# A change to a kernel

A Trainium2 kernel in raw Bass. Each change is traced through the code before it is run; then its result is given, and at the end why.

## The inputs

From the reference program:

~~~python
kernel_name = 'mk_recurrent_d2_jaxref_r8_e56ce1'
~~~

The reference program's inputs, by name, type and shape:

~~~text
L0_attn_x: float32 [4, 512, 128]
L0_attn_Wq: float32 [128, 128]
L0_attn_Wk: float32 [128, 128]
L0_attn_Wv: float32 [128, 128]
L0_attn_Wo: float32 [128, 128]
L0_attn_bo: float32 [128]
L0_attn_lambda_q1: float32 [8]
L0_attn_lambda_k1: float32 [8]
L0_attn_lambda_q2: float32 [8]
L0_attn_lambda_k2: float32 [8]
L0_attn_delta_gain: float32 [8]
L0_attn_cos_head_delta: float32 [8]
L0_attn_cos_logit_scale_raw: float32 []
L0_attn_subln_weight: float32 [16]
L0_ffn_Wqkv: float32 [384, 128]
L0_ffn_bqkv: float32 [384]
L0_ffn_Wo: float32 [128, 128]
L0_ffn_bo: float32 [128]
L0_ffn_g1: float32 [128]
L0_ffn_be1: float32 [128]
L0_ffn_g2: float32 [128]
L0_ffn_be2: float32 [128]
L0_ffn_Wg: float32 [8, 128]
L0_ffn_W1: float32 [8, 128, 512]
L0_ffn_b1: float32 [8, 512]
L0_ffn_W2: float32 [8, 512, 128]
L0_ffn_b2: float32 [8, 128]
L1_attn_in_proj_w: float32 [4, 512, 128]
L1_attn_conv_w: float32 [4, 256, 4]
L1_attn_conv_b: float32 [4, 256]
L1_attn_x_proj_w: float32 [4, 40, 256]
L1_attn_dt_proj_w: float32 [4, 256, 8]
L1_attn_dt_proj_b: float32 [4, 256]
L1_attn_A_log: float32 [4, 256, 16]
L1_attn_D: float32 [4, 256]
L1_attn_out_proj_w: float32 [4, 128, 256]
L1_ffn_router_w: float32 [8, 128]
L1_ffn_rg: float32 [8, 128, 512]
L1_ffn_ru: float32 [8, 128, 512]
L1_ffn_rd: float32 [8, 512, 128]
L1_ffn_sg: float32 [128, 1024]
L1_ffn_su: float32 [128, 1024]
L1_ffn_sd: float32 [1024, 128]
~~~

## The kernel

This version passes the check below. Parts that the changes do not touch are left out, as marked.

~~~python
import concourse.bass as bass
from concourse import mybir
from contextlib import ExitStack
fp32 = mybir.dt.float32
bf16 = mybir.dt.bfloat16
u32 = mybir.dt.uint32
ALU = mybir.AluOpType
ACT = mybir.ActivationFunctionType
AX = mybir.AxisListType
P = 128
B, N, D = 4, 512, 128
T = B * N
# ... lines 13 to 17 left out
    def __init__(self, engine, semaphore, start=0):
        self.engine, self.semaphore, self.done = engine, semaphore, start
    def __call__(self, instruction, then=None):
# ... lines 21 to 32 left out
def build_stages(nc, A, out):
    keep = ExitStack()
    with keep:
        def sb(stack, name, shape, dtype=fp32):
            return stack.enter_context(nc.sbuf_tensor(name, shape, dtype))
# ... lines 38 to 56 left out
        with keep0:
# ... lines 58 to 90 left out
            with st1:
# ... lines 92 to 137 left out
                with nc.Block() as block:
# ... lines 139 to 321 left out
                    def _(pool):
# ... lines 323 to 356 left out
                        for v in range(16):
                            weigh_values(v)
                            if v in (4, 6, 9, 12):
                                take_low_q((4, 6, 9, 12).index(v))
                    @block.scalar
                    def _(act):
# ... lines 363 to 390 left out
                        def norm_y(b):
                            act.wait_ge(s_yf, b + 1)
                            for t in range(4 * b, 4 * b + 4):
                                last = nc.scalar.activation(Y1[:, t, :], Y1[:, t, :], ACT.Identity, bias=off[:, t:t + 1], scale=rstd[:, t:t + 1])
# ... lines 395 to 544 left out
            with st2:
# ... lines 546 to 580 left out
                sem = lambda name: st2.enter_context(nc.semaphore(name))
# ... lines 582 to 597 left out
                with nc.Block() as block:
                    @block.sync
                    def _(sp):
# ... lines 601 to 626 left out
                        def turn(q, more):
                            for k in range(PER):
                                if more or k + AHEAD < PER:
# ... lines 630 to 634 left out
                                if k in (4, 5) and more:
# ... lines 636 to 645 left out
                    def _(pool):
# ... lines 647 to 682 left out
                        def turn(q, more):
                            for k in range(PER):
                                if k == PER // 2 and more:
                                    next_head(q, 0)
                                if more or k + AHEAD < PER:
                                    pool.wait_ge(s_dn, blk(q, k + 1))
                                    gather_weights(q, q * PER + (k + AHEAD), k % 2, k + AHEAD)
                            if more:
# ... lines 691 to 695 left out
                    def _(pe):
# ... lines 697 to 738 left out
                        def weigh(q, u, pair):
# ... lines 740 to 744 left out
                            for m in range(2):
                                for s in range(2):
                                    j = 2 * s + m
                                    mb = 2 * pair + m
                                    last = nc.tensor.matmul(bank_pv[32 * j:32 * j + 32, :], vh[i][:, 4 * b + mb, :], ex[:, u % 2, mb, s, :],
                                                            start=(pair == 0), stop=(pair == 1), tile_position=(0, 32 * j), skip_group_check=True)
# ... lines 751 to 937 left out
            with st3:
# ... lines 939 to 955 left out
                sem = lambda name: st3.enter_context(nc.semaphore(name))
# ... lines 957 to 963 left out
                with nc.Block() as block:
# ... lines 965 to 983 left out
                    def _(act):
                        def normed(b, dst, src, r, o, turn):
                            act.wait_ge(s_fac, 4 * turn + b + 1)
                            for t in range(4 * b, 4 * b + 4):
                                last = nc.scalar.activation(dst[:, t, :], src[:, t, :], ACT.Identity, bias=o[:, t:t + 1], scale=r[:, t:t + 1])
# ... lines 989 to 1100 left out
        with st4:
# ... lines 1102 to 1145 left out
            sem = lambda name: st4.enter_context(nc.semaphore(name))
# ... lines 1147 to 1157 left out
            with nc.Block() as block:
                @block.sync
                def _(sp):
# ... lines 1161 to 1198 left out
                    def turn(q, more):
                        for i in range(2):
                            if more:
# ... lines 1202 to 1260 left out
                def _(pe):
                    for s in (s_gu, s_od, s_tp, s_gu8, s_ed):
                        pe.sem_inc(s, LEAD)
                    mm = nc.tensor.matmul
                    pe.wait_ge(s_wr, 16 * 2)
                    for t in range(NT):
                        last = mm(r_bank[:, NE * t:NE * t + NE], XT[:, t // 4, P * (t % 4):P * (t % 4) + P], w_r[:, :], start=True, stop=True)
                    last.then_inc(s_lg4, 1)
                    pe.wait_ge(s_w4, 16 * 3)
                    def shared(c, fs):
                        for f in fs:
                            pe.wait_ge(s_hd, at(c, 8, f - 1))
                            mm(g_bank[f % 2][:, :], w_sg[:, P * f:P * f + P], XT[:, bass.ds(c, 1), :], start=True, stop=True)
                            mm(u_bank[f % 2][:, :], w_su[:, P * f:P * f + P], XT[:, bass.ds(c, 1), :], start=True, stop=True).then_inc(s_gu, 1)
                    def shared_down(c):
                        pe.wait_ge(s_hd, at(c, 8, 8))
                        pe.wait_ge(s_oc, at(c, 1, 0))
                        for t in range(4):
                            for f in range(8):
                                last = mm(o_bank[:, t, :], hid[:, 0, f, P * t:P * t + P], w_sd[:, f, :], start=(f == 0), stop=(f == 7))
# ... lines 1281 to 1284 left out
                    mm(x_bank[:, 0:P], below[:, :], sel[:, :, :].rearrange("p t e -> p (t e)"), start=True, stop=False)
                    mm(x_bank[:, 0:P], ones[:, :], cum[0][:, 0:NT, :].rearrange("p t e -> p (t e)"), start=False, stop=True).then_inc(s_rk, 1)
# ... lines 1287 to 1302 left out
                    def gate_up(q, i, f):
# ... lines 1304 to 1307 left out
                        mm(g_bank[f % 2][:, 0:CAP], w_rg[i][:, P * f:P * f + P], xgT[:, i, :], start=True, stop=True)
                        mm(u_bank[f % 2][:, 0:CAP], w_ru[i][:, P * f:P * f + P], xgT[:, i, :], start=True, stop=True).then_inc(s_gu8, 1)
                    def experts(q, more):
                        for i in range(2):
# ... lines 1312 to 1315 left out
                            elif more:
# ... lines 1317 to 1321 left out
                            elif more:
# ... lines 1323 to 1325 left out
                            for k in range(3):
                                r = min(P, CAP - P * k)
                                for f in range(4):
                                    last = mm(e_bank[0:r, k, :], hid[:, i, f, P * k:P * k + r], w_rd[i][:, f, :], start=(f == 0), stop=(f == 3))
# ... lines 1330 to 1336 left out
                def _(act):
# ... lines 1338 to 1367 left out
                    def experts(q, more):
                        for i in range(2):
# ... lines 1370 to 1373 left out
                            elif more:
# ... lines 1375 to 1379 left out
                            elif more:
# ... lines 1381 to 1464 left out
                        for i in range(2):
                            n = lambda per, k: at(q, 2 * per, i * per + k)
                            def take_homes():
                                dve.wait_ge(s_xg[i], q * 48 + 48)
                                dve.wait_ge(s_home, n(1, -1))
                                nc.vector.tensor_copy(part_of[:, i, :], xg[i][:, :, D + 1])
                                nc.vector.tensor_scalar(to_f[:, i, :], xg[i][:, :, D], -1.0, TOP, ALU.mult, ALU.add).then_inc(s_turned4, 1)
                                dve.wait_ge(s_turned4, q * 2 + (i + 1))
                                nc.vector.tensor_copy(to_u[i][:, :], to_f[:, i, :]).then_inc(s_to, 1)
                            for f in range(4):
                                if f == 2:
                                    take_homes()
                                dve.wait_ge(s_si8, n(4, f + 1))
                                if f == 0:
                                    dve.wait_ge(s_ed, n(1, -1))
                                TT(hid[:, i, f, 0:CAP], sil[:, f % 2, 0:CAP], u_bank[f % 2][:, 0:CAP], ALU.mult).then_inc(s_hd8, 1)
        keepx.close()
        st5 = ExitStack()
        with st5:
            UN = 32
            DR, HR, MR, GROUPS = 8, 8, 12, 4
            y_bank = [st5.enter_context(nc.psum_tensor(f"y_bank{i}", [P, 512], fp32)) for i in range(2)]
            dbx = [st5.enter_context(nc.psum_tensor(f"dbx{i}", [P, 512], fp32)) for i in range(3)]
            slots = st5.enter_context(nc.psum_tensor("slots", [P, 3, 512], fp32))
            slot = [slots[:, i, :] for i in range(3)]
            x_slot = [slot[1], slot[0]]
# ... lines 1491 to 1497 stand in the diff
            d_all = sb(st5, "d_all", [P, 4, 2])
            d_cur = sb(st5, "d_cur", [P, 2])
            d_diag = eo4[:, 0, 0:2, :]
            a_all = sb(st5, "a_all", [P, 4, UN])
            a_cur = sb(st5, "a_cur", [P, UN])
            fold = sb(st5, "fold_sb", [P, 32])
            dtr = sb(st5, "dtr", [P, 2, 8, 512])
            scaled = sb(st5, "scaled", [P, 3, 4, 8, 4, 32])
            Cc = sb(st5, "Cc", [P, 4, 512])
            BT = sb(st5, "BT", [P, 2, 4, 16])
            xc = sb(st5, "xc", [P, 2, 2, 512])
            du = sb(st5, "du", [P, 2, 512])
# ... lines 1510 to 1516 stand in the diff
            spread = hcm[:, MR - 1, :].rearrange("p (j c) -> p j c", c=P)
            back = dtr[:, 1, :, :].rearrange("p (i a) (t d) -> p i (a t) d", i=2, d=D)
            sem = lambda name: st5.enter_context(nc.semaphore(name))
            s_cst, s_wpre, s_wpost, s_wz, s_zero = map(sem, ("consts5", "pre_weights", "post_weights", "z_weights", "w_dt_cleared"))
            s_xi, s_z, s_xp, s_btp, s_dtp, s_dup, s_op = map(sem, ("xi_in_psum", "z_in_psum", "xproj_in_psum", "bT_in_psum", "dt_in_psum", "duT_in_psum", "out_in_psum"))
            s_xc, s_zs, s_dbc, s_dut, s_bt, s_ab, s_ln, s_out = map(sem, ("xc_ready", "zs_ready", "dbc_ready", "duT_ready", "bT_ready", "abs_and_exp_ready", "softplus_log", "x_of_layer"))
            s_ac, s_dd = map(sem, ("a_negated_and_of_layer", "d_diag_ready"))
            s_dt, s_dtc, s_dun, s_yv = map(sem, ("dt_in_psum_ready", "dt_copied", "du_ready", "yv_ready"))
            s_k = [sem(f"scaled_by_b{k}") for k in range(GROUPS)]
            s_bx, s_dec, s_sc, s_hc, s_ys, s_fm = map(sem, ("dbx_in_psum", "decay_ready", "scan_done", "hc_ready", "y_started", "hcm_folded"))
            s_bst, s_dst, s_cb = sem("bc_stored"), sem("dt_stored"), [sem(f"c_spread{k}") for k in range(GROUPS)]
            s_dtr = [sem(f"dt_spread{i}") for i in range(2)]
            s_gz, s_fin, s_turn, s_dsp, s_dcp = map(sem, ("ones_ready5", "mixture_steps", "turns_taken", "first_dt_spread", "first_dtr_ready"))
            s_gath = sem("shares_loaded")
            s_g6, s_t6, s_r6, s_x6 = map(sem, ("gate_ready", "s_by_token", "x_steps", "x_loaded"))
            s_o6 = sem("out_stored")
            x_last = dtr[:, 0, 0:4, :].rearrange("p a (t d) -> p (a t) d", d=D)
            turn_slot = (1, 0, 1, 0)
            units = [(p // 8, p % 8) for p in range(UN)]
            buffer_of = lambda l, n, k: (4 * (4 * l + n) + k) % 3
            ring_of = lambda l, b, p: (UN * (4 * l + b) + p) % MR
            at = lambda l, n, per, k: l * (4 * per) + (per * n + k)
            by_parity = lambda l, n, per: l * (2 * per) + per * (n // 2 + 1)
            def wait(engine, semaphore, value):
                if not (isinstance(value, int) and value <= 0):
                    engine.wait_ge(semaphore, value)
# ... lines 1543 to 1546 left out
            more = lambda l, n: not (l == 3 and n >= 4)
            hc_after = [p // 2 * 2 + 2 for p in range(UN)]
            with nc.Block() as block:
                @block.sync
                def _(sp):
# ... lines 1552 to 1559 left out
                    def load_pre(l):
# ... lines 1561 to 1563 left out
                        for r, columns in ((0, slice(0, P)), (64, slice(P, 2 * P))):
                            sp.dma_start(w_dt[r:r + 8, columns], one(A["w_dt"])[:, :, columns].rearrange("o p e -> p (o e)")).then_inc(s_wpre, 16)
                        for r, h in ((40, 0), (72, 1)):
                            sp.dma_start(w_dt[r:r + 1, P * h:P * h + P].rearrange("o (h p) -> o h p", p=P), one(A["pre_cols"])[:, :, 2 + h:3 + h].rearrange("o p h -> o h p"), allow_slow_non_contiguous=True).then_inc(s_wpre, 16)
# ... lines 1568 to 1570 left out
                    def store_bc(l, n):
                        turn(s_dbc, at(l, n, 1, 1))
                        sp.dma_start(bc_dram[n % 2], dbc[8:40, :]).then_inc(s_bst, 16)
# ... lines 1574 to 1589 left out
                    def step(l, b):
# ... lines 1591 to 1593 left out
                        if not more(l, b + 1):
# ... lines 1595 to 1604 left out
                        if b == 2 and l < 3:
                            turn(s_dtp, at(l, 3, 2, 2))
# ... lines 1607 to 1640 left out
                        sp.wait_ge(s_dtr[i], 64 * (7 + i))
                    sp.wait_ge(s_wz, 16 * 3)
                    sp.wait_ge(s_wpre, 112 * 4)
                @block.gpsimd
                def _(pool):
                    nc.gpsimd.memset(w_dt[:, :], 0.0).then_inc(s_zero, 1)
                    nc.gpsimd.memset(w_xp[:, :, :], 0.0).then_inc(s_zero, 1)
                    for i in range(2):
                        for k in range(3):
                            n = min(P, CAP - P * k)
                            nc.gpsimd.indirect_dma_start(mix_dram[:, :], bass.IndirectOffsetOnAxis(ap=to_u[i][0:n, k:k + 1], axis=0), eo4[0:n, i, k, :], None,
                                                         bounds_check=2 * T - 1, oob_is_err=False).then_inc(s_eh, 16)
                    def scale_by_b(l, n, k, x):
                        j, kk = x % 4, x // 4
                        if x % 8 == 0:
                            wait(pool, s_bx, at(l, n - 1, UN, 8 * k + 16))
                            pool.wait_ge(s_bt, at(l, n, 1, 1))
                            pool.wait_ge(s_dut, at(l, n, 1, 1))
                        nc.gpsimd.tensor_scalar(scaled[:, buffer_of(l, n, k), kk, :, j, :], duT[:, n % 2, kk, :].rearrange("p (g c) -> p g c", c=32),
                                                BT[:, n % 2, kk, 4 * k + j:4 * k + j + 1], 1.0, ALU.mult, ALU.mult).then_inc(s_k[k], 1)
                    def weigh(l, b, p):
                        k, g = units[p]
                        pool.wait_ge(s_sc, at(l, b, UN, p + 1))
                        if g % 4 == 1:
                            wait(pool, s_fm, at(l, b, 8, p // 4 - 2))
                        if g == 1:
                            pool.wait_ge(s_cb[k], at(l, b, 64, 64))
# ... lines 1668 to 1674 stand in the diff
                            if first(l, b) and p in (1, 3):
                                for x in range(4 * p - 4, 4 * p + 4):
                                    scale_by_b(l, b, 1, x)
                            elif first(l, b) and p in (5, 7):
                                for x in range(2 * p - 10, 2 * p - 6):
                                    scale_by_b(l, b, 2, x)
                            elif p in own_scales and not first(l, b):
                                k, some = own_scales[p]
                                for x in some:
                                    scale_by_b(l, b, k, x)
                            if p >= 23 and more(l, b + 1):
                                k, some = (1, (p - 23, p - 22)) if p < 31 else (2, (0, 1))
                                for x in some:
                                    scale_by_b(l, b + 1, k, x)
                    pool.wait_ge(s_bt, 1)
                    pool.wait_ge(s_dut, 1)
                    for x in range(10, 16):
                        scale_by_b(0, 0, 0, x)
                    for b in range(4):
                        step(0, b)
                    for l in range(1, 4):
                        for b in range(4):
                            step(l, b)
                @block.tensor
                def _(pe):
                    mm = nc.tensor.matmul
                    def xi(l, n, h, taps, dst=x_slot):
                        if taps[0] == 0:
                            if h == 1:
                                if layer(l, n) == 0:
                                    pe.wait_ge(s_wc, 16)
                                else:
                                    pe.wait_ge(s_win, 128 + 16 * layer(l, n))
                                if n >= 4:
                                    pe.wait_ge(s_out, at(l, n - 4, 1, 1))
                                else:
                                    wait(pe, s_out, at(l, n, 1, 1) - 4)
                                if dst is x_slot and not first(l, n):
                                    wait(pe, s_dtc, at(l, n - 1, 1, 2))
                            elif dst is x_slot:
                                wait(pe, s_dut, at(l, n, 1, 0))
                                wait(pe, s_k[0], at(l, n, 16, -8))
                        for d in taps:
                            last = mm(dst[h][:, d:512], w_tap[:, 3 - d, P * h:P * h + P], XT[:, n % 4, 0:512 - d], start=(d == 0), stop=(d == 3))
                        if taps[-1] == 3:
                            last.then_inc(s_xi, 1)
                    def z(l, n, h):
                        wait(pe, s_wz, layer(l, n) * 16)
                        pe.wait_ge(s_dut, at(l, n, 1, 1))
                        if h == 1:
                            pe.wait_ge(s_k[0], at(l, n, 16, 16))
                            wait(pe, s_out, at(l, n, 1, -1))
                        elif not first(l, n) and more(l, n + 1):
                            pe.wait_ge(s_xc, at(l, n + 1, 2, 1))
                        e = 256 + P * h
                        mm(slot[2 * h][:, :], w_in[:, e:e + P], XT[:, n % 4, :], start=True, stop=True).then_inc(s_z, 1)
                    def x_proj(l, n, h):
                        if h == 0:
                            if not first(l, n):
                                pe.wait_ge(s_zs, at(l, n - 1, 1, 1))
                            pe.wait_ge(s_xc, at(l, n, 2, 2))
                            pe.wait_ge(s_wpre, layer(l, n) * 112 + 112)
                        last = mm(slot[2][0:73, :], w_xp[:, h, :], xc[:, n % 2, h, :], start=(h == 0), stop=(h == 1))
                        if h == 1:
                            last.then_inc(s_xp, 1)
                    def turn_b(l, n):
                        pe.wait_ge(s_dbc, at(l, n, 1, 1))
                        for kk in range(4):
                            last = nc.tensor.transpose(slot[2][:, 40 * kk:40 * kk + 40], dbc[0:40, P * kk:P * kk + P], ident[0:40, 0:40])
                        last.then_inc(s_btp, 1)
# ... lines 1745 to 1751 stand in the diff
                            wait(pe, s_out, at(l, n - 1, 1, 0))
                        else:
                            pe.wait_ge(s_dtc, at(l, n, 1, 2))
                        pe.wait_ge(s_dun, at(l, n, 2, 2))
                        for q in range(4):
                            kk = 2 * i + q // 2
                            last = nc.tensor.transpose(slot[1 + i][:, P * q:P * q + P], du[:, q % 2, P * kk:P * kk + P], ident[:, :])
                        last.then_inc(s_dup, 1)
                    def out_proj(l, b, h):
                        if h == 0:
                            if more(l, b + 2):
                                pe.wait_ge(s_bt, at(l, b, 1, 3))
                            elif b == 2:
                                pe.wait_ge(s_zs, at(l, 3, 1, 1))
                            wait(pe, s_out, at(l, b, 1, 0))
                            pe.wait_ge(s_yv, at(l, b, 2, 2))
                            pe.wait_ge(s_wpost, l * 16 + (0 if b < 0 else 16))
                        last = mm(slot[2][:, :], w_out[:, h, :], zs[:, b % 2, h, :], start=(h == 0), stop=(h == 1))
                        if h == 1:
                            last.then_inc(s_op, 1)
                    def input_of(l, b, p):
                        k, g = units[p]
                        if g == 0:
                            pe.wait_ge(s_k[k], at(l, b, 16, 16))
                        if first(l, b) and p == 0:
                            pe.wait_ge(s_dcp, 8)
# ... lines 1778 to 1781 left out
                    def start_y(l, b, h):
# ... lines 1783 to 1785 left out
                        for q in range(4):
                            c = slice(32 * q, 32 * q + 32)
                            last = mm(y_bank[h][c, :], d_diag[:, h, c], xc[:, b % 2, h, :], start=True, stop=False, tile_position=(0, 32 * q), skip_group_check=True)
                        last.then_inc(s_ys, 1)
                    def fold_quad(l, b, k, h):
                        p = 8 * k + 4 * h
                        pe.wait_ge(s_hc, at(l, b, UN, p + 4))
                        for q in range(4):
                            last = mm(y_bank[h][32 * q:32 * q + 32, :], fold[:, :], hcm[:, ring_of(l, b, p + q), :], start=False, stop=(k == 3), tile_position=(0, 32 * q), skip_group_check=True)
                        last.then_inc(s_fm, 1)
                    def step(l, b):
                        n = b + 1
                        for v in range(UN):
                            input_of(l, b, v)
                            if first(l, b) and v == 2:
                                xi(0, 1, 0, (2, 3), y_bank)
                                for h in (1, 0):
                                    z(0, 0, h)
                            late = 2 if first(l, b) else 0
                            if more(l, n):
                                if v == (3 if late else 0):
                                    for h in range(2):
                                        x_proj(l, n, h)
                                if v == 4 + late:
                                    dt_proj(l, n)
                                if v == (8 if late else 6):
                                    turn_b(l, n)
                                if v in (16, 18):
                                    turn_du(l, n, (v - 16) // 2)
                                if v == 29:
# ... lines 1816 to 1825 stand in the diff
                                if v == 6:
                                    fold_quad(l, b - 1, 3, 1)
                                if v in (11, 12):
                                    out_proj(l, b - 1, v - 11)
                            if v in (9, 10):
                                start_y(l, b, v - 9)
                            if v == 12:
                                fold_quad(l, b, 0, 0)
                            if v == 14:
                                fold_quad(l, b, 0, 1)
                            if v == 18:
                                fold_quad(l, b, 1, 0)
                            if v == 22:
                                fold_quad(l, b, 1, 1)
                            if v == 25:
                                fold_quad(l, b, 2, 0)
                            if v == 30:
                                fold_quad(l, b, 2, 1)
                            if l == 3 and b == 3 and v in (3, 6, 24):
                                turn_out((3, 6, 24).index(v))
                    def turn_out(b):
                        pe.wait_ge(s_out, at(3, b, 1, 1))
                        if b < 2:
                            pe.wait_ge(s_zs, at(3, 3, 1, 1))
                        else:
                            pe.wait_ge(s_r6, 2 * b - 3)
                        for t in range(4):
                            last = nc.tensor.transpose(slot[turn_slot[b]][:, P * t:P * t + P], XT[:, b, P * t:P * t + P], ident[:, :])
                        last.then_inc(s_t6, 1)
                    every = (0, 1, 2, 3)
                    for h in (1, 0):
                        xi(0, 0, h, every)
# ... lines 1858 to 1861 left out
                    xi(0, 1, 1, every, y_bank)
                    xi(0, 1, 0, (0, 1), y_bank)
# ... lines 1864 to 1866 left out
                    for g in range(8):
                        pe.wait_ge(s_dtc, g // 4 + 1)
                        wait(pe, s_dcp, g - 2)
                        mm(dbx[g % 3][:, :], spread[:, g % 4, :], dt[:, g // 4, :], start=True, stop=True).then_inc(s_dsp, 1)
                    for b in range(4):
                        step(0, b)
                    for l in range(1, 4):
                        for b in range(4):
                            step(l, b)
                    fold_quad(3, 3, 3, 0)
                    fold_quad(3, 3, 3, 1)
                    for h in range(2):
                        out_proj(3, 3, h)
                    turn_out(3)
                @block.scalar
                def _(act):
                    def silu_xi(l, n, src=x_slot):
                        act.wait_ge(s_wpre, layer(l, n) * 112 + 112)
                        wait(act, s_ys, at(l, n - 1, 2, 0))
                        for h in (1, 0):
                            act.wait_ge(s_xi, at(l, n, 2, 2 - h))
                            nc.scalar.activation(xc[:, n % 2, h, :], src[h][:, :], ACT.Silu, bias=pre_cols[:, h:h + 1]).then_inc(s_xc, 1)
                    def silu_z(l, b):
                        wait(act, s_op, at(l, b, 1, -1))
                        act.wait_ge(s_z, at(l, b, 2, 2))
                        nc.scalar.activation(zs[:, b % 2, :, :], slots[:, 0:3:2, :], ACT.Silu).then_inc(s_zs, 1)
                    def copy_dbc(l, n):
# ... lines 1894 to 1900 stand in the diff
                        nc.scalar.activation(duT[:, n % 2, :, :].rearrange("p k c -> p (k c)"), slots[:, 1:3, :].rearrange("p i c -> p (i c)"), ACT.Copy).then_inc(s_dut, 1)
                    def copy_bt(l, n):
                        wait(act, s_k[2], at(l, n - 1, 16, 0))
                        act.wait_ge(s_btp, at(l, n, 1, 1))
                        nc.scalar.activation(BT[:, n % 2, :, :], slot[2][:, 0:160].rearrange("p (k c) -> p k c", c=40)[:, :, 8:24], ACT.Copy).then_inc(s_bt, 1)
                    def abs_dt(l, n):
                        wait(act, s_dst, at(l, n - 1, 16, 0))
                        act.wait_ge(s_dtp, at(l, n, 2, 2))
                        nc.scalar.activation(dt[:, :, :], slots[:, 0:2, :], ACT.Abs).then_inc(s_ab, 1)
                    def copy_dt(l, n):
                        act.wait_ge(s_dun, at(l, n, 2, 2))
                        nc.scalar.activation(dt[:, :, :], slots[:, 0:2, :], ACT.Copy).then_inc(s_dtc, 1)
                    def copy_first_dt(h):
                        act.wait_ge(s_dun, h + 1)
                        nc.scalar.activation(dt[:, h, :], slot[h][:, :], ACT.Copy).then_inc(s_dtc, 1)
                    def exp_dt(l, n):
                        act.wait_ge(s_ab, at(l, n, 2, 1))
                        nc.scalar.activation(dt[:, :, :], dt[:, :, :], ACT.Exp, scale=-1.0).then_inc(s_ab, 1)
                    def log_dt(l, n):
                        act.wait_ge(s_ab, at(l, n, 2, 2))
                        nc.scalar.activation(dt[:, :, :], dt[:, :, :], ACT.Ln, bias=1.0).then_inc(s_ln, 1)
                    def copy_out(l, b):
                        act.wait_ge(s_op, at(l, b, 1, 1))
                        nc.scalar.activation(XT[:, b % 4, :], slot[2][:, :], ACT.Copy).then_inc(s_out, 1)
                    def scale_by_b(l, n, k, x):
                        j, kk = x % 4, x // 4
                        if x % 8 == 0:
                            wait(act, s_bx, at(l, n - 1, UN, 8 * k + 16))
                            act.wait_ge(s_bt, at(l, n, 1, 1))
                            act.wait_ge(s_dut, at(l, n, 1, 1))
                        nc.scalar.activation(scaled[:, buffer_of(l, n, k), kk, :, j, :], duT[:, n % 2, kk, :].rearrange("p (g c) -> p g c", c=32),
                                             ACT.Copy, scale=BT[:, n % 2, kk, 4 * k + j:4 * k + j + 1]).then_inc(s_k[k], 1)
                    def d_of_layer(l):
                        wait(act, s_ys, at(l, 0, 2, 0))
                        nc.scalar.activation(d_cur[:, :], d_all[:, bass.ds(l, 1), :].rearrange("p l h -> p (l h)"), ACT.Copy).then_inc(s_ac, 1)
                        act.wait_ge(s_ac, l * 2 + 4)
                        for h in range(2):
                            nc.scalar.activation(d_diag[:, h, :], ident[:, :], ACT.Copy, scale=d_cur[:, h:h + 1]).then_inc(s_dd, 1)
                    def a_of_layer(l):
                        wait(act, s_dec, at(l, 0, UN, 0))
                        nc.scalar.activation(a_cur[:, :], a_all[:, bass.ds(l, 1), :].rearrange("p l u -> p (l u)"), ACT.Copy).then_inc(s_ac, 1)
                        act.wait_ge(s_ac, l * 2 + 3)
                    def decay(l, b, p):
                        k, g = units[p]
                        if first(l, b):
                            act.wait_ge(s_dcp, g + 1)
                        elif p == 0:
                            act.wait_ge(s_dtr[b % 2], by_parity(l, b, 64) - 64 * (1 - b % 2))
                        wait(act, s_sc, at(l, b, UN, p - DR + 1))
                        nc.scalar.activation(dec[:, p % DR, :], dtr[:, b % 2, g, :], ACT.Exp, scale=a_cur[:, 4 * g + k:4 * g + k + 1]).then_inc(s_dec, 1)
                    def step(l, b):
                        n = b + 1
                        if b == 0 and not first(l, b):
                            a_of_layer(l)
                        for w in range(UN):
                            decay(l, b, w)
# ... lines 1957 to 1962 stand in the diff
                                silu_xi(0, 1, y_bank)
                                silu_z(0, 0)
                                act.wait_ge(s_fin, 4)
                                nc.scalar.activation(GATE[:, :, :], GATE[:, :, :], ACT.Silu).then_inc(s_g6, 1)
                                act.preload_act_table_set("natural_log_exp_and_others")
                            if b == 0 and w == 6:
                                d_of_layer(l)
# ... lines 1970 to 1982 stand in the diff
                                if w == 21:
                                    copy_dut(l, n)
                                if w >= 28:
# ... lines 1986 to 1994 stand in the diff
                                scale_by_b(l, b, k, x + 1)
                    own_scales = {5: (2, 8), 6: (2, 10), 11: (2, 12), 12: (2, 14), 13: (3, 0), 14: (3, 2), 16: (3, 4), 17: (3, 6), 19: (3, 8), 20: (3, 10), 22: (3, 12), 23: (3, 14)}
                    silu_xi(0, 0)
                    act.preload_act_table_set("natural_log_exp_and_others")
                    copy_dbc(0, 0)
                    copy_bt(0, 0)
                    abs_dt(0, 0)
                    exp_dt(0, 0)
                    log_dt(0, 0)
                    for h in range(2):
                        copy_first_dt(h)
                    act.wait_ge(s_cst, 64)
                    flat = a_all[:, :, :].rearrange("p l u -> p (l u)")
                    nc.scalar.activation(flat, flat, ACT.Exp).then_inc(s_ac, 1)
                    act.wait_ge(s_ac, 1)
                    nc.scalar.activation(flat, flat, ACT.Copy, scale=-1.0).then_inc(s_ac, 1)
                    act.wait_ge(s_ac, 2)
                    a_of_layer(0)
                    copy_dut(0, 0)
                    for x in range(10):
                        scale_by_b(0, 0, 0, x)
                    for b in range(4):
                        step(0, b)
                    for l in range(1, 4):
                        for b in range(4):
                            step(l, b)
                    copy_out(3, 3)
# ... lines 2022 to 2027 stand in the diff
                            dve.wait_ge(s_ln, at(l, n, 1, 1))
                        nc.vector.scalar_tensor_tensor(slot[h][:, :], slot[h][:, :], 0.0, dt[:, h, :], ALU.max, ALU.add).then_inc(s_dt, 1)
                    def make_du(l, n, h):
                        wait(dve, s_dup, at(l, n, 2, 0))
                        dve.wait_ge(s_dt, at(l, n, 2, h + 1))
                        dve.wait_ge(s_xc, at(l, n, 2, 2))
                        TT(du[:, h, :], slot[h][:, :], xc[:, n % 2, h, :], ALU.mult).then_inc(s_dun, 1)
                    def gate_y(l, b, h):
                        if h == 0:
                            dve.wait_ge(s_fm, at(l, b, 8, 8))
                            dve.wait_ge(s_zs, at(l, b, 1, 1))
                        TT(zs[:, b % 2, h, :], y_bank[h][:, :], zs[:, b % 2, h, :], ALU.mult).then_inc(s_yv, 1)
                    def mix(i, h):
                        dve.wait_ge(s_gath, 64)
                        if i == 1:
                            dve.wait_ge(s_fin, h + 1)
                        TT(GATE[:, 8 * h:8 * h + 8, :], GATE[:, 8 * h:8 * h + 8, :], back[:, i, 8 * h:8 * h + 8, :], ALU.add).then_inc(s_fin, 1)
                    def scale_by_b(l, n, kk):
# ... lines 2046 to 2052 stand in the diff
                           BT[:, n % 2, kk, 0:4].unsqueeze(1).unsqueeze(3).broadcast_to([P, 8, 4, 32]), ALU.mult).then_inc(s_k[0], 4)
                    def scan(l, b, p):
                        k, g = units[p]
                        dve.wait_ge(s_dec, at(l, b, UN, p + 1))
                        dve.wait_ge(s_bx, at(l, b, UN, p + 1))
                        wait(dve, s_hc, at(l, b, UN, hc_after[p - HR] if p >= HR else hc_after[p - HR + UN] - UN))
                        nc.vector.tensor_tensor_scan(hs[:, p % HR, :], dec[:, p % DR, :], dbx[bank_of[p]][:, :], 0.0, ALU.mult, ALU.add).then_inc(s_sc, 1)
                    def step(l, b):
# ... lines 2061 to 2068 stand in the diff
                                gate_out((9, 14, 29).index(u))
                            if u in (9, 10) and more(l, n):
                                make_dt(l, n, u - 9)
                            if u in (10, 11) and more(l, n):
                                make_du(l, n, u - 10)
                    def gate_out(b):
                        tl = slice(4 * b, 4 * b + 4)
                        dve.wait_ge(s_t6, b + 1)
                        dve.wait_ge(s_g6, 1)
                        TT(GATE[:, tl, :], slot[turn_slot[b]].rearrange("p (t d) -> p t d", d=D), GATE[:, tl, :], ALU.mult).then_inc(s_r6, 1)
                        dve.wait_ge(s_r6, 2 * b + 1)
                        dve.wait_ge(s_x6, 16)
                        TT(x_last[:, tl, :], x_last[:, tl, :], GATE[:, tl, :], ALU.add).then_inc(s_r6, 1)
                    for h in range(2):
                        make_dt(0, 0, h)
                        make_du(0, 0, h)
                    for i in range(2):
                        for h in range(2):
                            mix(i, h)
                    for g in range(8):
                        dve.wait_ge(s_dsp, g + 1)
                        nc.vector.tensor_copy(dtr[:, 0, g, :], dbx[g % 3][:, :]).then_inc(s_dcp, 1)
                    for b in range(4):
                        step(0, b)
                    for l in range(1, 4):
                        for b in range(4):
                            step(l, b)
# ... lines 2096 to 2098 left out
def laid_out(i):
# ... lines 2100 to 2107 left out
    a = {
# ... lines 2109 to 2122 left out
        "w_dt": wrap(t2(f("L1_attn_dt_proj_w"))),
# ... lines 2124 to 2146 left out
~~~

## The check

Each version is built for the chip and then run in the instruction-level simulator with its race detector on. The run must end, and the outputs must be finite and agree with the reference within bounds. A version can fail by a data race, a semaphore race, a deadlock, NaN or inf, wrong values, a read of memory that it has not written, or a refusal by the build. The simulator fills memory that was never written with NaN and refuses most reads of bytes that still belong to an earlier tile.

## Change 1, to the kernel above

~~~diff
--- before.py
+++ after.py
@@ -1491,7 +1491,7 @@
             dt_dram = nc.dram_tensor("dt_turn", [2, 256, 512], fp32).ap()
             bc_dram = nc.dram_tensor("bc_turn", [2, 32, 512], fp32).ap()
             w_xp = sb(st5, "w_xp", [P, 2, 73])
-            w_dt = sb(st5, "w_dt", [73, 256])
+            w_dt = sb(st5, "w_dt", [P, 256])
             one_row = sb(st5, "one_row", [73, 1])
             pre_cols = sb(st5, "pre_cols", [P, 4])
             w_out = sb(st5, "w_out", [P, 2, D])
@@ -1510,7 +1510,7 @@
             zs = sb(st5, "zs", [P, 2, 2, 512])
             dt = sb(st5, "dt", [P, 2, 512])
             duT = sb(st5, "duT", [P, 2, 4, 256])
-            dbc = sb(st5, "dbc", [73, 512])
+            dbc = sb(st5, "dbc", [P, 512])
             dec = sb(st5, "decay", [P, DR, 512])
             hs = sb(st5, "hs", [P, HR, 512])
             hcm = sb(st5, "hcm", [P, MR, 512])
@@ -1668,7 +1668,7 @@
                         r = ring_of(l, b, p)
                         nc.gpsimd.tensor_tensor(hcm[:, r - 1:r + 1, :], hs[:, p % HR - 1:p % HR + 1, :],
                                                 Cc[:, k:k + 1, :].broadcast_to([P, 2, 512]), ALU.mult).then_inc(s_hc, 2)
-                    own_scales = {1: (2, (2, 3)), 3: (2, (4, 5)), 5: (2, (6, 7))}
+                    own_scales = {1: (2, (2, 3)), 3: (2, (4, 5))}
                     def step(l, b):
                         for p in range(1, UN, 2):
                             weigh(l, b, p)
@@ -1745,7 +1745,7 @@
                     def dt_proj(l, n):
                         pe.wait_ge(s_dbc, at(l, n, 1, 1))
                         mm(slot[0][:, :], w_dt[0:64, 0:P], dbc[0:64, :], start=True, stop=True, tile_position=(0, 0)).then_inc(s_dtp, 1)
-                        mm(slot[1][:, :], w_dt[64:73, P:2 * P], dbc[64:73, :], start=True, stop=True, tile_position=(64, 0)).then_inc(s_dtp, 1)
+                        mm(slot[1][:, :], w_dt[64:P, P:2 * P], dbc[64:P, :], start=True, stop=True, tile_position=(64, 0)).then_inc(s_dtp, 1)
                     def turn_du(l, n, i):
                         if i == 1:
                             pe.wait_ge(s_bt, at(l, n, 1, 1))
@@ -1816,10 +1816,10 @@
                                     for h in (1, 0):
                                         z(l, n, h)
                             if more(l, n + 1):
-                                if v in (17, 19, 20, 22):
-                                    xi(l, n + 1, 1, ((17, 19, 20, 22).index(v),))
-                                if v in (24, 25, 26, 27):
-                                    xi(l, n + 1, 0, ((24, 25, 26, 27).index(v),))
+                                if v in (17, 19, 20, 21):
+                                    xi(l, n + 1, 1, ((17, 19, 20, 21).index(v),))
+                                if v in (23, 24, 25, 26):
+                                    xi(l, n + 1, 0, (v - 23,))
                             if not first(l, b):
                                 if v == 1:
                                     fold_quad(l, b - 1, 3, 0)
@@ -1894,7 +1894,7 @@
                         wait(act, s_bst, at(l, n, 16, 0))
                         act.wait_ge(s_gz, 1)
                         act.wait_ge(s_xp, at(l, n, 1, 1))
-                        nc.scalar.activation(dbc[:, :], slot[2][0:73, :], ACT.Identity, bias=one_row[:, 0:1]).then_inc(s_dbc, 1)
+                        nc.scalar.activation(dbc[0:73, :], slot[2][0:73, :], ACT.Identity, bias=one_row[:, 0:1]).then_inc(s_dbc, 1)
                     def copy_dut(l, n):
                         wait(act, s_k[2], at(l, n - 1, 16, 0))
                         act.wait_ge(s_dup, at(l, n, 2, 2))
@@ -1957,6 +1957,8 @@
                             if w == 1 and not first(l, b):
                                 if more(l, n):
                                     silu_xi(l, n)
+                                for x in (12, 13):
+                                    scale_by_b(l, b, 1, x)
                                 silu_z(l, b)
                                 act.preload_act_table_set("natural_log_exp_and_others")
                             if w == 5 and first(l, b):
@@ -1970,13 +1972,14 @@
                             if more(l, n):
                                 if w == (6 if first(l, b) else 3):
                                     copy_dbc(l, n)
-                                if w == (9 if first(l, b) else 7):
+                                early = 0 if first(l, b) else 1
+                                if w == 8 - early:
+                                    abs_dt(l, n)
+                                if w == 9 + early:
                                     copy_bt(l, n)
-                                if w == 8:
-                                    abs_dt(l, n)
-                                if w == 9:
+                                if w == 9 - early:
                                     exp_dt(l, n)
-                                if w == 10:
+                                if w == 10 - early:
                                     log_dt(l, n)
                                 if w == 15:
                                     copy_dt(l, n)
@@ -1986,9 +1989,12 @@
                                     scale_by_b(l, n, 1, w - 20)
                             if w == 16 and not first(l, b):
                                 copy_out(l, b - 1)
-                            if w in (2, 4) and not first(l, b):
-                                for x in (w + 10, w + 11):
+                            if w == 4 and not first(l, b):
+                                for x in (14, 15):
                                     scale_by_b(l, b, 1, x)
+                            if w == 8 and not first(l, b):
+                                for x in (6, 7):
+                                    scale_by_b(l, b, 2, x)
                             if w in own_scales:
                                 k, x = own_scales[w]
                                 scale_by_b(l, b, k, x)
@@ -2022,6 +2028,7 @@
                 @block.vector
                 def _(dve):
                     TT = nc.vector.tensor_tensor
+                    nc.vector.memset(dbc[64:P, :], 0.0)
                     TT(one_row[:, :], ident[0:73, 40:41], ident[0:73, 72:73], ALU.add).then_inc(s_gz, 1)
                     def make_dt(l, n, h):
                         if h == 0:
@@ -2046,7 +2053,7 @@
                         if kk == 0:
                             wait(dve, s_bx, at(l, n - 1, UN, 16))
                             dve.wait_ge(s_bt, at(l, n, 1, 1))
-                            dve.wait_ge(s_dut, at(l, n, 1, 1))
+                            dve.wait_ge(s_dup, at(l, n, 2, 2))
                         columns = 256 * (kk % 2)
                         TT(scaled[:, buffer_of(l, n, 0), kk, :, :, :],
                            slot[1 + kk // 2][:, columns:columns + 256].rearrange("p (g c) -> p g c", c=32).unsqueeze(2).broadcast_to([P, 8, 4, 32]),
@@ -2061,8 +2068,8 @@
                         n = b + 1
                         for u in range(UN):
                             scan(l, b, u)
-                            if u in (20, 22, 24, 26) and more(l, n):
-                                scale_by_b(l, n, (u - 20) // 2)
+                            if u in (17, 19, 21, 23) and more(l, n):
+                                scale_by_b(l, n, (u - 17) // 2)
                             if u in (7, 8) and not first(l, b):
                                 gate_y(l, b - 1, u - 7)
                             if l == 3 and b == 3 and u in (9, 14, 29):
~~~

### Trace

1. The diff, hunk by hunk:
- `w_dt` goes from 73 to 128 partitions, still 256 fp32 columns.
- `dbc` goes from 73 to 128 partitions, still 512 columns.
- Pool `own_scales` loses `5: (2, (6, 7))`, two increments of `s_k[2]`.
- The second `dt_proj` matmul contracts partitions 64..127 instead of 64..72, into `slot[1]`.
- `xi` taps move: h=1 to v 17, 19, 20, 21; h=0 (`slot[1]`) to v 23..26.
- `copy_dbc` names `dbc[0:73, :]`.
- ACT issues k=1, x=12,13 at w=1 before `silu_z`.
- For non-first steps `abs_dt`, `exp_dt`, `log_dt` move to w 7, 8, 9 and `copy_bt` to w 10.
- ACT issues k=1, x=14,15 at w=4, and k=2, x=6,7 at w=8.
- DVE adds a `memset` of `dbc[64:P]`.
- DVE `scale_by_b` waits on `s_dup` instead of `s_dut`, and runs at u 17, 19, 21, 23.

2. Widened operands. Could rows 73..127 be unwritten? Pool runs `memset(w_dt[:, :], 0.0)`, which now covers 128 rows, and the printed loads write only rows 0..7, 64..71, 40 and 72. For `dbc`, the DVE memset fills rows 64..127 and `copy_dbc` writes 0..72, so 73..127 stay zero. The extra products are 0·0. Space does not grow, since fewer partitions already reserve the same bytes on all 128.

3. Is the memset ordered before `copy_dbc` overwrites rows 64..72? The next DVE instruction is the `one_row` TT, which increments `s_gz`, and ACT has `act.wait_ge(s_gz, 1)`. The Trainium skill gives VectorE a strict FIFO queue, with the next op starting after the pipe empties. PE then waits `s_dbc`. The chain memset, `s_gz`, `s_dbc`, `dt_proj` holds.

4. Row tiles. K=64 at `(64, 0)` takes partitions 64..127, and the first matmul takes 0..63. Different row tiles of one tiling mode may not write one bank and quadrant together, but these go to `slot[1]` and `slot[0]`, separate 2 KiB banks. Legal.

5. Count of `s_k[2]` for a non-first block: Pool x=0,1 at p=31 of the previous step; Pool 2,3 at p=1 and 4,5 at p=3; ACT 6,7 at w=8; ACT 8..15 through its own table at w 5, 6, 11, 12. The total is 16, each x once. For a first block Pool does 0..7, and the new ACT lines are excluded by `not first(l, b)`.

6. Could ACT's x=6 write a `scaled` buffer still being read? It has no wait of its own because 6 % 8 is not 0. At w=5 ACT ran x=8, whose branch waits `s_bx` at `at(l, b-1, 32, 32)`, all `input_of` transposes of the previous block. That is earlier on the same queue, so the bytes are free.

7. k=1: Pool does 0..7, ACT does 8..11 at w 28..31 of the previous step, then 12,13 at w=1 and 14,15 at w=4. The x=8 wait precedes the others. PE needs 16 only at v=8. Neither of the w=1 instructions waits, so `silu_z` is only delayed.

8. `copy_bt` at w=10 now follows `log_dt`. Its `slot[2]` data come from `turn_b` at v=6. The next writer, `out_proj(l, b-1, 0)` at v=11, waits `s_bt` at 4l+b+2, exactly the count after this copy. Decay at w=10 needs `s_sc` only 3 into the block, so ACT does not depend on v=11. `abs_dt` at w=7 needs `dt_proj` at v=4, which needs `copy_dbc` at w=3. No cycle appears. Step (0,0) has `early = 0` and keeps its old order.

9. Moved `xi` for block n+1, h=0, at v=23: it waits `s_dut` for block n and `s_k[0]` ≥ 16(n+1)-8, that is, DVE's kk=0,1. These now sit at u=17 and 19, and `copy_dut` sits at w=21. Writing `slot[1]` is thus ordered after both readers. `z` on `slot[2]` waits `s_dut` and all 16 of `s_k[0]`.

10. Does DVE at u=17 deadlock on `s_dup`? It needs `turn_du(l, n, 1)` at v=18. That needs `s_bt` (w=10), `s_out` (w=16) and `s_dun` (u=11). Scan 17 has already been issued, so PE's inputs have their scans. Pool's weigh and the folds up to v=18 precede that point. No printed line closes a cycle.

11. DVE's input and destination. `turn_du` writes `slot[1]` then `slot[2]`; `s_dup` at 8l+2n+2 means both are done. `BT` is covered by `s_bt`. Buffer `buffer_of(l, n, 0)` was last used by k=1 of block n-1, and `s_bx` ≥ 16 into that block covers units 8..15. The values read are right.

12. What did `s_dut` do there besides? DVE reads `slot[1 + kk // 2]`, not `duT`. ACT's `copy_dut` reads `slots[:, 1:3, :]`, the same two banks on all 128 partitions, then increments `s_dut`. The old wait put every DVE read after that ACT read.

13. After the change both wait for the same event: `act.wait_ge(s_dup, at(l, n, 2, 2))` and `dve.wait_ge(s_dup, at(l, n, 2, 2))`. Take l=0, n=1: both release at 4. Is there another edge? In the printed DVE waits, `s_bx` 16 and `s_bt` 2 both precede `copy_dut`. ACT's other wait is `s_k[2]` at 0, skipped by `wait`. Decay 21 waits `s_sc` ≥ 14, met by scans before u=17. Nothing printed orders kk=0 against `copy_dut`.

14. Do they meet in time? ACT may lead the scans by eight (`p - DR + 1`), so ACT at w=21 and DVE at u=17 can both be parked on `s_dup`. Then DVE kk=0 reads `slot[1]` while ACT streams `slot[1]` and `slot[2]`. The pattern recurs for every block with `more(l, n)`.

15. Is read against read harmless? The Trainium skill's PSUM page says that any two different engines in one bank and quadrant at once raise `PSUM_COLLISION`, ScalarE read with VectorE read included, and that the readers mostly get wrong data. The printed passing code keeps such pairs apart elsewhere: `copy_dt` waits `s_dun`, so it follows `make_du`'s reads of the same slots.

16. Weighing: the counts, buffers, zero rows and waits of the other hunks close. The one open place is the `slot[1]`/`slot[2]` read by DVE beside `copy_dut`, with no ordering edge on any schedule. The forecast is an unordered PSUM bank conflict, first at block n=1 of layer 0. The doubt left is whether the detector counts two reads as a conflict; if it does not, the rest traces clean.

Verdict before the run: it fails with a data race (chance of passing: 44 in 100).

### Result

The version failed with a data race.

~~~text
PsumBankConflict: PSUM bank conflict (core 0): DVE READ(slots) and the earlier Activation READ(slots) both use PSUM bank 6, partitions 0-31, and nothing orders them: the earlier instruction is Activation instruction #633 and engine DVE is only synchronized with Activation instructions through #622.
Prior Instruction I-12804 : ACT Activation wait:S[duT_in_psum]>=4 out=[dt.float32@duT_set+1024:[[2048, 128], [1, 1024]]] in=[dt.float32@slots_set+512:[[1536, 128], [1, 1024]], 0, 1, 0] func=ActivationFunctionType.Copy  update:S[duT_ready]++1
Current Instruction I-15086 : DVE TensorTensor out=[dt.float32@scaled_set+4096:[[12288, 128], [1, 1024]]] in=[dt.float32@slots_set+512:[[1536, 128], [32, 8], [0, 4], [1, 32]], dt.float32@BT_set+64:[[128, 128], [0, 8], [1, 4], [0, 32]]] op=AluOpType.mult  update:S[scaled_by_b0]+=4
~~~

## Trying a fix

Steps 12 to 15 found this: I-12804 is `copy_dut` at `duT_in_psum>=4`, I-15086 is DVE kk=0, both reading `slot[1]` in bank 6. The last ordered Activation instruction is #622, short of #633. DVE must wait for `s_dut`; only the changed wait line is at fault.

~~~diff
--- before.py
+++ after.py
@@ -2054,5 +2054,5 @@
                             wait(dve, s_bx, at(l, n - 1, UN, 16))
                             dve.wait_ge(s_bt, at(l, n, 1, 1))
-                            dve.wait_ge(s_dup, at(l, n, 2, 2))
+                            dve.wait_ge(s_dut, at(l, n, 1, 1))
                         columns = 256 * (kk % 2)
                         TT(scaled[:, buffer_of(l, n, 0), kk, :, :, :],
~~~

`s_dut` at 4l+n+1 is posted by `copy_dut`, so all four DVE reads follow it. The new risk is a deadlock at u=17: ACT must reach w=21, whose decay needs 14 scans of the block, and scan 17 is already issued; `turn_du` at v=18 was required before too. PE at v=23 then needs u=19, which is reachable. Faults hidden behind the first stop remain possible but none was found in the printed counts. Chance of passing: 85 in 100.

The patched version passed the check.

The run confirms that the restored `s_dut` wait closes the conflict and that the deadlock named as a risk at u=17 does not occur; the patched version was not run on a chip. The patch cures the fault and keeps the earlier places u 17, 19, 21, 23. It gives up DVE's start before `copy_dut`: scan 18 stands behind a wait for ACT's w=21. The other hunks passed together, none tested alone.

## Why change 1 failed

The deciding rule is on the Trainium skill's PSUM page: two different engines on one bank and 32-partition quadrant must be ordered, reads against reads included. Before the change `s_dut`, incremented when `copy_dut` completes, gave that order. A chip could meet this fault: overlapping ScalarE and VectorE reads raise `PSUM_COLLISION` and mostly return wrong data. How often the two overlap was not measured.

The trace in hindsight. Steps 12 to 15 decided it, and their counts hold on recounting.

Step 3 is false in its reason: "with the next op starting after the pipe empties". The vector page says that an op that is not held starts earlier. The memset is still ordered before the TT by that page's held rule: its output starts at partition 64, quadrant 2, and `one_row` at quadrant 0, so the TT is held.

The doubt of step 16, whether two reads count as a conflict, is settled: they do. The patched version showed no second fault.

To carry over. When a wait on a reader's completion semaphore is dropped or replaced by an earlier one, such as the semaphore that released that reader, check whether both engines then read one PSUM bank and quadrant: read against read still needs an order.
